# A change to a kernel

A Trainium2 kernel in raw Bass. Each change is traced through the code before it is run; then its result is given, and at the end why.

## The inputs

From the reference program:

~~~python
kernel_name = 'mk_adj_ffn_d1_adj_r2_be54ae'
_drawn_inputs = setup_inputs
def setup_inputs(seed: int=0):
    np.random.seed(seed)
    _w = jnp.asarray
    def _rec_inputs():
        import jax
        import jax.numpy as jnp
        _gk = jax.random.key(seed)
        x = -0.000125 + 0.9999 * jax.random.normal(jax.random.fold_in(_gk, 1), (16, 512, 256), jnp.float32)
        _a = jax.random.bernoulli(jax.random.fold_in(_gk, 2), 0.015625, (512, 512))
        _a = jnp.logical_or(_a, jnp.swapaxes(_a, -1, -2))
        _a = jnp.logical_or(_a, jnp.eye(512, dtype=bool))
        _af = _a.astype(jnp.float32)
        adj = _af
        return (x, adj)
    x, adj = _rec_inputs()
    def _L0_gnn_setup():
        import jax, jax.numpy as jnp
        import numpy as np
        ALPHA = 0.2
        key = jax.random.key(seed)
        k0, k1, k2, k3 = jax.random.split(key, 4)
        B, N, C, F = (64, 512, 256, 256)
        x = jax.random.normal(k0, (B, N, C), dtype=jnp.float32)
        W = jax.random.normal(k1, (C, F), dtype=jnp.float32) * (1.414 / np.sqrt(C + F))
        a = jax.random.normal(k2, (2 * F, 1), dtype=jnp.float32) * (1.414 / np.sqrt(2 * F + 1))
        beta = jnp.ones((1,), dtype=jnp.float32)
        mask = (jax.random.uniform(k3, (N, N)) < 0.3).astype(jnp.float32)
        return {'x': x, 'W': W, 'a': a, 'beta': beta, 'mask': mask}
    _L0_gnn_all = _L0_gnn_setup()
    _L0_gnn_in = {k: v for k, v in _L0_gnn_all.items() if k in ('W', 'a', 'beta')}
    del _L0_gnn_all
    def _L0_ffn_setup():
        import jax, jax.numpy as jnp
        import numpy as np
        B, S, D, DFF, E, K = (4, 1024, 256, 512, 8, 2)
        key = jax.random.key(seed)
        ks = jax.random.split(key, 5)
        x = jax.random.normal(ks[0], (B, S, D), dtype=jnp.float32)
        Wg = jax.random.normal(ks[1], (D, E), dtype=jnp.float32) * 0.02
        bg = jnp.zeros((E,), dtype=jnp.float32)
        W1 = jax.random.normal(ks[2], (E, D, 2 * DFF), dtype=jnp.float32) * 0.02
        b1 = jnp.zeros((E, 2 * DFF), dtype=jnp.float32)
        W2 = jax.random.normal(ks[3], (E, DFF, D), dtype=jnp.float32) * 0.02
        b2 = jnp.zeros((E, D), dtype=jnp.float32)
        return {'x': x, 'Wg': Wg, 'bg': bg, 'W1': W1, 'b1': b1, 'W2': W2, 'b2': b2}
    _L0_ffn_all = _L0_ffn_setup()
    _L0_ffn_in = {k: v for k, v in _L0_ffn_all.items() if k in ('Wg', 'bg', 'W1', 'b1', 'W2', 'b2')}
    del _L0_ffn_all
    return {'x': x, 'adj': adj, 'L0_gnn_W': _L0_gnn_in['W'], 'L0_gnn_a': _L0_gnn_in['a'], 'L0_gnn_beta': _L0_gnn_in['beta'], 'L0_ffn_Wg': _L0_ffn_in['Wg'], 'L0_ffn_bg': _L0_ffn_in['bg'], 'L0_ffn_W1': _L0_ffn_in['W1'], 'L0_ffn_b1': _L0_ffn_in['b1'], 'L0_ffn_W2': _L0_ffn_in['W2'], 'L0_ffn_b2': _L0_ffn_in['b2']}
def setup_inputs(seed=0):
    import zlib
    import numpy as np
    out = dict(_drawn_inputs(seed))
    spreads = {'L0_ffn_bg': (0.0, 0.301), 'L0_ffn_b1': (0.0, 0.8), 'L0_ffn_b2': (0.0, 0.1)}
    factors = {'L0_ffn_W1': 3.885, 'L0_ffn_W2': 3.853}
    for name, (base, spread) in spreads.items():
        noise = np.random.default_rng([zlib.crc32(name.encode()), seed]).standard_normal(out[name].shape)
        drawn = base * np.exp(spread * noise) if base else spread * noise
        out[name] = jnp.asarray(drawn.astype(out[name].dtype))
    for name, factor in factors.items():
        out[name] = (out[name] * factor).astype(out[name].dtype)
    return out
~~~

## The kernel

This version passes the check below. Parts that the changes do not touch are left out, as marked.

~~~python
from contextlib import ExitStack
import concourse.bass as bass
# ... lines 3 to 8 stand in the diff
ALU = mybir.AluOpType
ACT = mybir.ActivationFunctionType
AX = mybir.AxisListType.X
P = 128
T = 256
JT = T // P
# ... lines 15 to 19 left out
def wait(eng, semaphore, value):
    if not isinstance(value, int) or value >= 1:
        eng.wait_ge(semaphore, value)
def build_gat_moe(nc, x, adj, gW, ga, gbeta, Wg, bg, W1, b1, W2, b2, out):
    B, N, C = x.shape
    NI = N // P
    KC = C // P
    E = Wg.shape[1]
    DFF = W2.shape[1]
    FA = DFF // P
# ... lines 30 to 32 left out
    TOK = B * N
    NT = 2 * TOK // T + E - 1
    R = TOK + T
    NCH = E * KC
    assert NCH == B and KC == 2 and KF == 2 * KC and NT % 2 == 1
    x_v = x.rearrange("b (p n) c -> b p n c", n=NI)
# ... lines 39 to 54 stand in the diff
        for d in shape[1:]:
            size *= d
        t = nc.alloc_sbuf_tensor_at(name, list(shape), dt, offset=at[0])
        at[0] += (size + 31) // 32 * 32
        assert at[0] <= nc.sbuf_usable_end, (name, at[0])
        return t
    w1h = sb("w1h", [P, E * KC, H1], F16)
    w1l = sb("w1l", [P, E * KC, H1], F16)
    w2h = sb("w2h", [P, E * KF, C], F16)
    w2l = sb("w2l", [P, E * KF, C], F16)
# ... lines 65 to 71 stand in the diff
    ones16 = sb("ones16", [P, P], BF16)
    idf = sb("idf", [P, P], F32)
    phase = at[0]
    wst1 = sb("wst1", [P, H1], F32)
    wst2 = sb("wst2", [P, KC, C], F32)
    xt = [sb(f"xt{i}", [P, NI, C], F32) for i in range(2)]
    xn = sb("xn", [P, NI, C], F32)
    xT = sb("xT", [P, KC, N], F32)
    tokc = [sb(f"tokc{i}", [P, NI], F32) for i in range(2)]
# ... lines 81 to 84 left out
    wx = sb("wx", [P, KC, C + 1], F32)
    av = sb("av", [P, 2 * C], F32)
# ... lines 87 to 89 left out
    bgb = sb("bgb", [P, NI, E], F32)
    wg = sb("wg", [P, KC, E], F32)
    iota2 = sb("iota2", [P, 2 * NI, E], F32)
# ... lines 93 to 99 stand in the diff
    ez = sb("ez", [P, NI, C], F32)
    at_s = [sb(f"at_s{i}", [P, N], F32) for i in range(2)]
    em = [sb(f"em{i}", [P, N], F32) for i in range(2)]
# ... lines 103 to 107 left out
    mv2 = sb("mv2", [P, NI, 2], F32)
# ... lines 109 to 112 left out
    rs2 = sb("rs2", [P, NI], F32)
# ... lines 114 to 118 left out
    mx = sb("mx", [P, NI, E], F32)
    ix = sb("ix", [P, NI, E], U32)
    ixf = sb("ixf", [P, 2, NI], F32)
# ... lines 122 to 126 left out
    slot = [sb(f"slot{i}", [P, 2 * NI], I32) for i in range(2)]
    at[0] = phase
    cnt = sb("cnt", [P, E], F32)
    cnti = sb("cnti", [P, E], I32)
    cntp = sb("cntp", [P, E], I32)
    nti = sb("nti", [P, E], I32)
# ... lines 133 to 135 left out
    ge = sb("ge", [P, NT, E], F32)
    gn = sb("gn", [P, NT, E], F32)
    ex = sb("ex", [P, NT], F32)
    stt = sb("stt", [P, NT], F32)
# ... lines 140 to 146 stand in the diff
    ah = [sb(f"ah{i}", [P, KF, T], F16) for i in range(2)]
    al = [sb(f"al{i}", [P, KF, T], F16) for i in range(2)]
    ys = [sb(f"ys{i}", [P, JT, C], F32) for i in range(2)]
    tok = [sb(f"tok{i}", [P, JT], I32) for i in range(2)]
    wden = sb("wden", [P, JT], F32)
    wsel = sb("wsel", [P, JT], F32)
    winv = sb("winv", [P, JT], F32)
    wrow = [sb(f"wrow{i}", [P, JT], F32) for i in range(2)]
    with ExitStack() as ctx:
        bank = [ctx.enter_context(nc.psum_tensor(f"bank{i}", [P, 512], F32)) for i in range(8)]
        gate_ps = bank[3][:, 0:NI * E]
        rank_ps = bank[7][:, C:C + NI * E], bank[4][:, 0:NI * E]
        def sem(name):
            return ctx.enter_context(nc.semaphore(name))
# ... lines 161 to 167 left out
        scattered = [sem(f"scattered{i}") for i in range(2)]
# ... lines 169 to 199 left out
        ln2_st = sem("ln2_st")
        ln2_mv = sem("ln2_mv")
# ... lines 202 to 207 stand in the diff
        lg_done = sem("lg_done")
        mx_done = sem("mx_done")
# ... lines 210 to 219 left out
        d_done = sem("d_done")
        ed_done = sem("ed_done")
# ... lines 222 to 225 left out
        tb = sem("tb")
        table = sem("table")
# ... lines 228 to 236 stand in the diff
        ah_done = sem("ah_done")
        al_done = sem("al_done")
# ... lines 239 to 245 left out
        adj_nat = [xr[i][:, :, :].rearrange("p n c -> p (n c)").rearrange("p (n j) -> p n j", j=N) for i in range(2)]
# ... lines 247 to 249 left out
        def graph_steps(eng, step, tail=0):
# ... lines 251 to 254 left out
            with eng.Fori(3, (B - tail) // 2) as j:
# ... lines 256 to 262 left out
        def next_graph(G):
# ... lines 264 to 266 left out
            return (q + s, 1 - s) if not isinstance(q, int) or 2 * q + s + 1 < B else None
# ... lines 268 to 270 left out
        def _(sp):
            sp.dma_start(xt[0][:, :, :], x_v[0]).then_inc(x_in[0], 16)
            sp.dma_start(av[:, :], ga.rearrange("f o -> (f o)").partition_broadcast(P)).then_inc(gnn_in, 16)
            def more_constants():
                for i in range(2):
                    sp.dma_start(adj_nat[i], adj_v[:, 2 * i:2 * i + 2, :]).then_inc(adj_in, 16)
                sp.dma_start(wg[:, :, :], Wg.rearrange("(k p) e -> p k e", p=P)).then_inc(rest_in, 16)
                for n in range(NI):
                    sp.dma_start(bgb[:, n, :], bg.partition_broadcast(P)).then_inc(rest_in, 16)
                sp.dma_start(b1n[:, :], b1.rearrange("e (m p) -> (e m) p", p=P)).then_inc(rest_in, 16)
                sp.dma_start(b2b[:, :, :], b2.rearrange("e c -> (e c)").partition_broadcast(P)).then_inc(rest_in, 16)
# ... lines 282 to 288 stand in the diff
                    b = 2 * q + s
                    if not isinstance(b, int) or b + 1 < B:
                        wait(sp, xn_done, NI * b)
                        sp.dma_start(xt[1 - s][:, :, :], x_v[b + 1]).then_inc(x_in[1 - s], 16)
                    wait(sp, wlo_done, 2 * b)
                    sp.dma_start(wst1[:, :], W1_v[b]).then_inc(w_in, 16)
                    sp.dma_start(wst2[:, :, :], W2_v[b]).then_inc(w_in, 16)
                    if isinstance(b, int) and b == 0:
                        more_constants()
                    if isinstance(b, int) and b == 1:
                        padding()
                if G[3]:
                    q, s = G[3]
                    b = 2 * q + s
                    sp.wait_ge(x1_done, b + 1)
                    sp.dma_start(x1_v[b], xr[s][:, :, :]).then_inc(x1_out[s], 16)
                if G[1]:
                    q, s = G[1]
                    b = 2 * q + s
                    if not isinstance(q, int) or q >= 1:
                        sp.wait_ge(x1_out[s], 16 * q)
                        sp.wait_ge(xn2_done, (b - 1) * NI)
                    else:
                        sp.wait_ge(masked, 2)
                    sp.dma_start(xr[s][:, :, :], x_v[b]).then_inc(xr_in[s], 16)
            graph_steps(sp, step, tail=2)
            sp.wait_ge(table, 1)
            for e in range(E):
                c_e = sp.value_load(cnti[0:1, e:e + 1], min_val=0, max_val=TOK)
                sp.dma_start(tile_of(rows_d[bass.ds(c_e + e * R, T), :]), pad[:, :, :]).then_inc(zdone, 16)
            sp.wait_ge(zdone, 16 * (E + 2))
            for s in range(2):
                sp.wait_ge(scattered[s], 16 * 2 * NI * (B // 2))
# ... lines 322 to 337 stand in the diff
            sp.wait_ge(added[1], 16 * JT * (NT // 2))
        @block.gpsimd
        def _(pool):
# ... lines 341 to 344 left out
            pool.iota(iota2[:, :, :], pattern=[[0, 2 * NI], [1, E]], base=0, channel_multiplier=0, allow_small_or_imprecise_dtypes=True).then_inc(onesd, 1)
            for s in range(2):
# ... lines 347 to 353 stand in the diff
                b = 2 * q + s
                pool.wait_ge(ln1_mv, NI * b + NI)
                pool.nop(nofuse=True)
                pool.tensor_scalar(ve1[:, :], mv1[:, :, 1], 1.0, EPS, ALU.mult, ALU.add).then_inc(ve1_done, 1)
# ... lines 358 to 363 left out
            for n in range(NI):
                src = adj_nat[n // 2][:, n % 2, :].rearrange("p (q m) -> p m q", m=NI)
                i_ = pool.tensor_scalar(mask[:, n, :].rearrange("p (m q) -> p m q", m=NI), src, 1.0, 1.0, ALU.mult, ALU.mult)
# ... lines 367 to 373 stand in the diff
            def step(G):
                if G[1]:
# ... lines 376 to 381 left out
                    pool.tensor_scalar(zb[s][:, :, :], hs[s][:, :, 0:C], betat[:, 0:1], -1.0, ALU.mult, ALU.add).then_inc(bh_done, 1)
                if G[3]:
# ... lines 384 to 387 left out
                    pool.tensor_scalar(ve2[:, :], mv2[:, :, 1], EPS, 1.0 / (SX * SX), ALU.add, ALU.mult).then_inc(ve2_done, 1)
                    pool.wait_ge(ve2_done, b + 1)
                    wait(pool, xn2_done, NI * b)
                    pool.tensor_tensor(rs2[:, :], ve2[:, :], halfs[:, :], ALU.pow).then_inc(rs2_done, 1)
                if G[0]:
# ... lines 393 to 396 left out
                    pool.tensor_scalar(wst1[:, :], wst1[:, :], SW, 1.0, ALU.mult, ALU.mult).then_inc(wsc_done, 1)
                    pool.tensor_scalar(wst2[:, :, :], wst2[:, :, :], SW, 1.0, ALU.mult, ALU.mult).then_inc(wsc_done, 1)
                if next_graph(G) and not G[4] and G[1]:
                    rstd1(*next_graph(G))
                if G[0]:
# ... lines 402 to 405 left out
                    pool.tensor_tensor(w1l[:, b, :], wst1[:, :], w1h[:, b, :], ALU.subtract).then_inc(wlo_done, 1)
                    pool.tensor_tensor(w2l[:, bass.ds(b * KC, KC), :], wst2[:, :, :], w2h[:, bass.ds(b * KC, KC), :], ALU.subtract).then_inc(wlo_done, 1)
                if next_graph(G) and G[4]:
                    rstd1(*next_graph(G))
                if G[4]:
# ... lines 411 to 424 stand in the diff
                wait(pool, added[1 - s], 16 * JT * before)
                pool.nop(nofuse=True)
                for j in range(JT):
                    pool.indirect_dma_start(
                        out=acc_d, out_offset=bass.IndirectOffsetOnAxis(ap=tok[s][:, j:j + 1], axis=0),
                        in_=ys[s][:, j, :], in_offset=None, compute_op=ALU.add).then_inc(added[s], 16)
# ... lines 431 to 434 left out
            with pool.Fori(1, (NT - 1) // 2) as j:
                add(2 * j, 0, j)
                add(2 * j + 1, 1, j + 1)
            add(NT - 1, 0, NT // 2)
        @block.tensor
        def _(pe):
# ... lines 441 to 461 left out
            def transpose_x(front):
# ... lines 463 to 465 left out
                for k in range(KC):
                    wait(pe, x2T_sb, KC * (b - 4) + k + 1)
                    for n in range(NI):
                        i_ = pe.transpose(bank[k][:, n * P:(n + 1) * P], xn[:, n, k * P:(k + 1) * P], idf[:, :])
                    i_.then_inc(t1_done, 1)
            def project(front, n0):
# ... lines 472 to 474 left out
                for n in range(n0, n0 + 2):
# ... lines 476 to 478 left out
                    for k in range(KC):
                        i_ = pe.matmul(bank[3 + n % 2][:, 0:C + 1], xT[:, k, n * P:(n + 1) * P], wx[:, k, :],
                                       start=(k == 0), stop=(k == KC - 1))
                    i_.then_inc(h_ps, 1)
            def spread_s2(front):
# ... lines 484 to 487 left out
                for k in range(KC):
                    i_ = pe.matmul(bank[2][:, :], wa2r[:, k, :], xT[:, k, :], start=(k == 0), stop=(k == KC - 1))
                i_.then_inc(s2_ps, 1)
            def transpose_p(mid, i):
# ... lines 492 to 495 left out
                for j in range(NI):
                    i_ = pe.transpose(bank[5 + i % 2][:, j * P:(j + 1) * P], pb[i % 2][:, j * P:(j + 1) * P], idf[:, :])
                i_.then_inc(pt_ps, 1)
            def attend(mid, i):
# ... lines 500 to 503 left out
                for j in range(NI):
                    i_ = pe.matmul(bank[7][:, 0:C], pT[i % 2][:, j, :], hs[s][:, j, 0:C],
                                   start=(j == 0), stop=(j == NI - 1))
                i_.then_inc(att_ps, 1)
            def transpose_x1(back):
                q, s = back
                b = 2 * q + s
                pe.wait_ge(xn2_done, NI * b + NI)
# ... lines 512 to 518 stand in the diff
                b = 2 * q + s
                pe.wait_ge(x2T_sb, KC * b + KC)
                if isinstance(b, int) and b == 0:
                    pe.wait_ge(rest_in, 16 * REST)
                pe.wait_ge(h_sb, min(NI * (b + 4), NI * B) if isinstance(b, int) else NI * (b + 4))
                for n in range(NI):
                    for k in range(KC):
                        i_ = pe.matmul(gate_ps[:, n * E:(n + 1) * E], x2T[:, k, n * P:(n + 1) * P], wg[:, k, :],
                                       start=(k == 0), stop=(k == KC - 1))
                i_.then_inc(gate_done, 1)
            def ranks(back, ps):
# ... lines 530 to 532 left out
                if isinstance(b, int) and b == 0:
# ... lines 534 to 536 left out
                if ps is rank_ps[0]:
                    pe.wait_ge(z_done, min(NI * (b + 2) + 3, NI * B) if isinstance(b, int) else NI * (b + 2) + 3)
# ... lines 539 to 545 left out
            pe.wait_ge(wa_done, 5)
            graph_steps(pe, step)
            pe.wait_ge(rest_in, 16 * REST)
# ... lines 549 to 563 stand in the diff
                        o = bank[2 + m][:, half * T:(half + 1) * T]
                        f = (half * FA + m) * P
                        terms = [(w1h, 0, 0), (w1h, 0, 1), (w1l, 0, 0)]
                        n_ = 0
                        for w, _, h in terms:
                            for k in range(KC):
                                i_ = pe.matmul(o, w[:, e * KC + k, f:f + P], xsT[s][:, h * KC + k, :],
                                               start=(n_ == 0), stop=(n_ == 3 * KC - 1))
                                n_ += 1
                    i_.then_inc(ag_ps, 1)
            def results(t, s, e):
                pe.wait_ge(al_done, FA * t + FA)
                wait(pe, yb_done, t - 1)
                for j in range(JT):
                    n_ = 0
                    for k in range(KF):
                        for a, w in ((ah, w2h), (ah, w2l), (al, w2h)):
                            i_ = pe.matmul(bank[6 + s][:, j * C:(j + 1) * C], a[s][:, k, j * P:(j + 1) * P],
                                           w[:, e * KF + k, :], start=(n_ == 0), stop=(n_ == 3 * KF - 1))
                            n_ += 1
                i_.then_inc(y_ps, 1)
# ... lines 585 to 613 stand in the diff
            sc.dma_start(wx[:, :, 0:C], gW.rearrange("(k p) f -> p k f", p=P)).then_inc(gnn_in, 16)
            sc.dma_start(betat[:, :], gbeta.partition_broadcast(P)).then_inc(gnn_in, 16)
            def step(G):
                for t in range(NI):
# ... lines 618 to 622 left out
                        plus_s1(G[0], 0)
                    if m := tile_at(G, t, 2):
# ... lines 625 to 634 stand in the diff
                        q, s = G[0]
                        b = 2 * q + s
                        for k in range(KC):
                            sc.wait_ge(t1_done, KC * b + k + 1)
                            wait(sc, s2_ps, b)
                            act_(xT[:, k, :], bank[k][:, :], ACT.Copy).then_inc(xT_sb, 1)
                    if t == 3 and G[2]:
                        q, s = G[2]
                        b = 2 * q + s
                        sc.wait_ge(z_done, NI * b + NI)
                        wait(sc, x1_done, b)
                        act_(ez[:, :, :], zb[s][:, :, :], ACT.Exp, bias=onesf[:, 0:1]).then_inc(ez_done, 1)
                    if t == 3 and G[3]:
                        q, s = G[3]
                        b = 2 * q + s
                        for k in range(KC):
                            sc.wait_ge(t2_done, KC * b + k + 1)
                            wait(sc, gate_done, b)
                            act_(x2T[:, k, :], bank[k][:, :], ACT.Copy).then_inc(x2T_sb, 1)
                    if t >= 2 and G[0]:
                        q, s = G[0]
                        b = 2 * q + s
                        for n in range(2 * t - 4, 2 * t - 2):
                            sc.wait_ge(h_ps, NI * b + n + 1)
                            if n == 0:
                                wait(sc, att_ps, NI * (b - 1))
                                wait(sc, bh_done, b - 1)
                            act_(hs[s][:, n, :], bank[3 + n % 2][:, 0:C + 1], ACT.Copy).then_inc(h_sb, 1)
            def normalise(q, s):
                b = 2 * q + s
                sc.wait_ge(nm1_done, b + 1)
                wait(sc, t1_done, KC * b)
                for n in range(NI):
                    act_(xn[:, n, :], xt[s][:, n, :], ACT.Identity, bias=nm1[:, n:n + 1], scale=rs1[:, n:n + 1]).then_inc(xn_done, 1)
            def whi(b):
                sc.wait_ge(w_in, 32 * b + 32)
                sc.nop(nofuse=True)
                act_(w1h[:, b, :], wst1[:, :], ACT.Copy, scale=SW).then_inc(whi_done, 1)
                act_(w2h[:, bass.ds(b * KC, KC), :], wst2[:, :, :], ACT.Copy, scale=SW).then_inc(whi_done, 1)
            def plus_s1(mid, i):
# ... lines 675 to 677 left out
                sc.wait_ge(s2_ps, b + 1)
                sc.wait_ge(h_sb, NI * b + i + 1)
                wait(sc, em_done, g - 1)
                act_(at_s[i % 2][:, :], bank[2][:, :], ACT.Identity, bias=hs[s][:, i, C:C + 1]).then_inc(a_done, 1)
            def probs(mid, i):
                q, s = mid
                g = NI * (2 * q + s) + i
                sc.wait_ge(nm_done, g + 1)
                wait(sc, ri_done, g - 3)
                wait(sc, pt_ps, g - 1)
                act_(pb[i % 2][:, :], em[i % 2][:, :], ACT.Exp, bias=nmax[:, i % 2, :], accum_out=rsum[:, i, :]).then_inc(p_done, 1)
            def probs_t(mid, i):
                q, s = mid
                g = NI * (2 * q + s) + i
                sc.wait_ge(pt_ps, g + 1)
                wait(sc, att_ps, g - 1)
                act_(pT[i % 2][:, :, :], bank[5 + i % 2][:, :].rearrange("p (j r) -> p j r", j=NI), ACT.Copy).then_inc(pt_sb, 1)
            sc.wait_ge(onesd, 1)
            act_(warm[:, :], warm[:, :], ACT.Exp)
            graph_steps(sc, step)
# ... lines 698 to 708 stand in the diff
                    wait(sc, act_done, FA * t + m - 1)
# ... lines 710 to 717 stand in the diff
            def high(t, s, m):
                sc.wait_ge(act_done, FA * t + m + 1)
# ... lines 720 to 732 stand in the diff
                b = 2 * q + s
                ve.wait_ge(x_in[s], 16 * q + 16)
# ... lines 735 to 745 left out
            for k in range(KC):
                ve.tensor_tensor_reduce(ez[:, k, :], wx[:, k, 0:C], av[:, 0:C], 1.0, 0.0, ALU.mult, ALU.add, wx[:, k, C:C + 1]).then_inc(wa_done, 1)
                ve.tensor_tensor_reduce(ez[:, 2 + k, :], wx[:, k, 0:C], av[:, C:2 * C], 1.0, 0.0, ALU.mult, ALU.add, wa2[:, k:k + 1]).then_inc(wa_done, 1)
            ve.wait_ge(wa_done, 4)
            ve.wait_ge(onesd, 5)
            for k in range(KC):
                i_ = ve.tensor_scalar(wa2r[:, k, :], onesf[:, :], wa2[:, k:k + 1], None, ALU.mult)
            i_.then_inc(wa_done, 1)
            def step(G):
                for t in range(NI):
# ... lines 756 to 787 left out
                    if t == 0 and G[3]:
                        moments2_end(*G[3])
# ... lines 790 to 795 stand in the diff
                        q, s = G[2]
                        b = 2 * q + s
                        ve.wait_ge(xr_in[s], 16 * q + 16)
                        ve.wait_ge(z_done, NI * b + NI)
                        ve.scalar_tensor_tensor(xr[s][:, :, :], zb[s][:, :, :], -1.0, xr[s][:, :, :], ALU.max, ALU.add).then_inc(rl_done, 1)
            def shift(q, s):
                b = 2 * q + s
                ve.wait_ge(rs1_done, b + 1)
                wait(ve, xn_done, NI * b)
                ve.scalar_tensor_tensor(nm1[:, :], mv1[:, :, 0], -1.0, rs1[:, :], ALU.mult, ALU.mult).then_inc(nm1_done, 1)
# ... lines 806 to 815 stand in the diff
                ve.wait_ge(rl_done, b + 1)
                ve.scalar_tensor_tensor(xr[s][:, :, :], ez[:, :, :], 1.0, xr[s][:, :, :], ALU.min, ALU.add).then_inc(x1_done, 1)
            def moments2(q, s):
# ... lines 819 to 821 left out
                for n in range(NI):
                    ve.bn_stats(st2[:, n, :], xr[s][:, n, :]).then_inc(ln2_st, 1)
            def moments2_end(q, s):
                ve.wait_ge(ln2_st, NI * (2 * q + s) + NI)
                ve.nop(nofuse=True)
                for n in range(NI):
                    ve.bn_aggr(mv2[:, n, :], st2[:, n, :]).then_inc(ln2_mv, 1)
            def leaky(mid, i):
# ... lines 830 to 832 left out
                ve.scalar_tensor_tensor(at_s[i % 2][:, :], at_s[i % 2][:, :], ALPHA, at_s[i % 2][:, :], ALU.mult, ALU.max).then_inc(lr_done, 1)
            def scores(mid, i):
# ... lines 835 to 837 left out
                if isinstance(g, int) and g < NI:
# ... lines 839 to 841 left out
                ve.tensor_tensor_reduce(em[i % 2][:, :], at_s[i % 2][:, :], mask[:, i, :], 1.0, -3.0e38, ALU.mult, ALU.max, rmax[:, i % 2, :]).then_inc(em_done, 1)
            def attended(mid, i):
# ... lines 844 to 852 left out
                ve.scalar_tensor_tensor(zb[s][:, i, :], bank[7][:, 0:C], rinv[:, i % 2, :],
                                        zb[s][:, i, :], ALU.mult, ALU.add).then_inc(z_done, 1)
            def negate(mid, i):
# ... lines 856 to 858 left out
                ve.tensor_scalar(nmax[:, i % 2, :], rmax[:, i % 2, :], -1.0, None, ALU.mult).then_inc(nm_done, 1)
            def logits(back):
                q, s = back
                b = 2 * q + s
                if isinstance(b, int) and b == 0:
                    ve.wait_ge(rest_in, 16 * REST)
                ve.wait_ge(gate_done, b + 1)
                ve.scalar_tensor_tensor(lg[:, :, :], gate_ps.rearrange("p (n e) -> p n e", e=E), 1.0 / SX, bgb[:, :, :], ALU.mult, ALU.add).then_inc(lg_done, 1)
            def maxima(back):
# ... lines 868 to 870 left out
                for n in range(NI):
                    ve.max(mx[:, n, :], lg[:, n, :]).then_inc(mx_done, 1)
            def experts(back):
                q, s = back
                b = 2 * q + s
                ve.wait_ge(mx_done, NI * b + NI)
# ... lines 877 to 883 stand in the diff
                ve.wait_ge(ix_done, NI * b + NI)
                ve.tensor_copy(ixf[:, :, :], ix[:, :, 0:2].rearrange("p n k -> p k n")).then_inc(ixf_done, 1)
            def one_hots(back):
# ... lines 887 to 889 left out
                ve.tensor_tensor(oh[:, :, :], iota2[:, :, :], ixf[:, :, :].rearrange("p k n -> p (k n)").unsqueeze(2).broadcast_to((P, 2 * NI, E)), ALU.is_equal).then_inc(oh_done, 1)
# ... lines 891 to 896 left out
            def ranked(back, ps):
# ... lines 898 to 902 left out
                if ps is rank_ps[0]:
                    ve.wait_ge(att_ps, min(NI * (b + 3), NI * B) if isinstance(b, int) else NI * (b + 3))
                for k in range(2):
                    i_ = ve.tensor_tensor(rk[:, k * NI:(k + 1) * NI, :], oh[:, k * NI:(k + 1) * NI, :],
                                          ps.rearrange("p (n e) -> p n e", e=E), ALU.mult)
                i_.then_inc(rk_done, 1)
            def slots(back):
                q, s = back
                b = 2 * q + s
                ve.wait_ge(rk_done, b + 1)
# ... lines 913 to 920 stand in the diff
                ve.scalar_tensor_tensor(slot[s][:, :], ixf[:, :, :].rearrange("p k n -> p (k n)"), float(R), rkr[:, :], ALU.mult, ALU.add).then_inc(slot_done, 1)
            ve.wait_ge(consts, 2)
            ve.tensor_copy(ones16[:, :], onesf[:, :])
            ve.tensor_copy(tri[:, :], trif[:, :]).then_inc(wa_done, 1)
            graph_steps(ve, step, tail=2)
            n_ = 0
            def then(i_):
                nonlocal n_
                i_.then_inc(tb, 1)
# ... lines 930 to 932 left out
            then(ve.tensor_copy(cnt[:, :], bank[2][:, 0:E]))
            ve.tensor_copy(cnti[:, :], cnt[:, :]).then_inc(table, 1)
            ve.memset(one8[:, :], 1.0)
            then(ve.tensor_scalar(cntp[:, :], cnt[:, :], float(T - 1), None, ALU.add))
            then(ve.tensor_scalar(nti[:, :], cntp[:, :], T.bit_length() - 1, None, ALU.logical_shift_right))
            then(ve.tensor_copy(ntf[:, :], nti[:, :]))
            then(ve.tensor_tensor_scan(ends[:, :], one8[:, :], ntf[:, :], 0.0, ALU.mult, ALU.add))
            then(ve.tensor_tensor(ge[:, :, :], s_io[:, :].unsqueeze(2).broadcast_to((P, NT, E)), ends[:, :].unsqueeze(1).broadcast_to((P, NT, E)), ALU.is_ge))
            ve.tensor_reduce(ex[:, :], ge[:, :, :], AX, ALU.add)
            then(ve.tensor_tensor(gn[:, :, :], ge[:, :, :], ntf[:, :].unsqueeze(1).broadcast_to((P, NT, E)), ALU.mult))
            then(ve.tensor_reduce(stt[:, :], gn[:, :, :], AX, ALU.add))
            ve.tensor_scalar(tabe[:, :], ex[:, :], float(E - 1), None, ALU.min)
            then(ve.tensor_tensor(srow[:, :], s_io[:, :], stt[:, :], ALU.subtract))
            then(ve.tensor_scalar(srow[:, :], srow[:, :], float(T), None, ALU.mult))
            then(ve.scalar_tensor_tensor(srow[:, :], ex[:, :], float(R), srow[:, :], ALU.mult, ALU.add))
            then(ve.tensor_scalar(tabr[:, :], srow[:, :], float(E * R), None, ALU.min))
            ve.nop().then_inc(table, 2)
            ve.wait_ge(b1t_ps, 1)
# ... lines 951 to 961 stand in the diff
                    wait(ve, ah_done, FA * t + m - 1)
# ... lines 963 to 976 stand in the diff
                ve.wait_ge(wm, 3 * t + 2)
                ve.reciprocal(winv[:, :], wden[:, :]).then_inc(wm, 1)
                ve.wait_ge(wm, 3 * t + 3)
                ve.tensor_tensor(wrow[s][:, :], wsel[:, :], winv[:, :], ALU.mult).then_inc(wrow_done, 1)
            def added_before(t, s):
                return 16 * JT * ((t - s) // 2) if isinstance(t, int) else t * (8 * JT) - 8 * JT * s
            def low(t, s, m):
                ve.wait_ge(ah_done, FA * t + m + 1)
                ve.wait_ge(act_done, FA * t + m + 1)
                ve.scalar_tensor_tensor(al[s][:, m, :], act[m % 2][:, :], SA / (SX * SW), ah[s][:, m, :], ALU.mult, ALU.subtract).then_inc(al_done, 1)
            def result(t, s):
                e = ve.value_load(tabe[0:1, bass.ds(t, 1)], min_val=0, max_val=E - 1)
                ve.wait_ge(y_ps, t + 1)
                wait(ve, added[s], added_before(t, s))
                ve.scalar_tensor_tensor(ys[s][:, :, :], bank[6 + s][:, :].rearrange("p (j c) -> p j c", j=JT), 1.0 / (SA * SW),
                                        b2b[:, bass.ds(e, 1), :].broadcast_to((P, JT, C)), ALU.mult, ALU.add).then_inc(yb_done, 1)
                ve.wait_ge(yb_done, t + 1)
                ve.wait_ge(wrow_done, t + 1)
# ... lines 995 to 1001 stand in the diff
            tile(2, 0)
            result(1, 1)
            tile(3, 1)
            result(2, 0)
            with ve.Fori(2, (NT - 1) // 2) as j:
                tile(2 * j, 0)
# ... lines 1008 to 1014 stand in the diff
_OUT = (16, 512, 256)
def kernel(**inputs):
# ... lines 1017 to 1022 left out
    for name in _INS:
        a = _np.ascontiguousarray(inputs[name])
        arrays[f"in_{name}_dram"] = a
        args.append(nc.dram_tensor(f"in_{name}_dram", a.shape, _mybir.dt.from_np(a.dtype), kind="ExternalInput").ap())
    b, n, c = _OUT
    args.append(nc.dram_tensor("out_dram", (b * n + T, c), _mybir.dt.float32, kind="ExternalOutput").ap())
    build_gat_moe(nc, *args)
    r = _run(nc, [arrays], core_ids=[0])
    return r.results[0]["out_dram"][:b * n].reshape(_OUT)
~~~

## The check

Each version is built for the chip and then run in the instruction-level simulator with its race detector on. The run must end, and the outputs must be finite and agree with the reference within bounds. A version can fail by a data race, a semaphore race, a deadlock, NaN or inf, wrong values, a read of memory that it has not written, or a refusal by the build. The simulator fills memory that was never written with NaN and refuses most reads of bytes that still belong to an earlier tile. The race detector takes semaphore waits and drains, with what follows from them, as order. Queue order serves between TensorE's matmuls and transposes, except in the row-tile case below; on another engine it does not order a compute instruction's write after an earlier compute instruction's read, whatever the distance. It also counts as data races, when nothing orders them, two engines on one PSUM bank and 32-partition quadrant, reads included; two matmuls from different row tiles of one tiling mode into one bank and quadrant; and two Pool instructions in which different Q7 cores both read or both write the same 16 partitions, the cores being counted from each operand's start partition. A wait on an engine's compute instruction covers its earlier compute instructions. Most reads of SBUF or PSUM bytes last written under another tensor's name are refused, padding included.

## Change 1, to the kernel above

~~~diff
--- before.py
+++ after.py
@@ -3,6 +3,7 @@
 from concourse import mybir
 F32 = mybir.dt.float32
 F16 = mybir.dt.float16
+I16 = mybir.dt.int16
 BF16 = mybir.dt.bfloat16
 I32 = mybir.dt.int32
 U32 = mybir.dt.uint32
@@ -39,16 +40,18 @@
     adj_v = adj.rearrange("(p n) j -> p n j", n=NI)
     W1_v = W1.rearrange("e (k p) f -> (e k) p f", p=P)
     W2_v = W2.rearrange("e (a k p) c -> (e a) p k c", p=P, k=KC)
-    RW = C + 4
-    TOKEN, ED, E0 = C, C + 1, C + 2
-    rows_d = nc.dram_tensor("expert_rows", (E * R + T, RW), F32, kind="Internal").ap()
+    RW = 2 * C + 8
+    META = 2 * C
+    TOKEN, ED, E0 = 0, 1, 2
+    rows_d = nc.dram_tensor("expert_rows", (E * R + T, RW), I16, kind="Internal").ap()
     acc_d = out
     assert out.shape[0] == TOK + T
     x1_v = acc_d[0:TOK, :].rearrange("(b p n) c -> b p n c", p=P, n=NI)
     def tile_of(rows):
         return rows.rearrange("(p j) c -> p j c", j=JT)
     def meta(t, k, dt=F32):
-        return t[:, :, k:k + 1].bitcast(dt)[:, :, 0]
+        o = t.shape[2] - 8 + 2 * k
+        return t[:, :, o:o + 2].bitcast(dt)[:, :, 0]
     at = [(nc.sbuf_base + 31) // 32 * 32]
     def sb(name, shape, dt):
         size = mybir.dt.size(dt)
@@ -65,7 +68,7 @@
     b1T = sb("b1T", [P, E * MT], F32)
     b1S = sb("b1S", [P, E * MT], F32)
     b2b = sb("b2b", [P, E, C], F32)
-    pad = sb("pad", [P, JT, RW], F32)
+    pad = sb("pad", [P, JT, RW], I16)
     s_io = sb("s_io", [P, NT], F32)
     macc = sb("macc", [P, E], BF16)
     warm = sb("warm", [P, 1], F32)
@@ -93,7 +96,8 @@
     halfs = sb("halfs", [P, NI], F32)
     mask = sb("mask", [P, NI, N], F32)
     xr = [sb(f"xr{i}", [P, NI, C], F32) for i in range(2)]
-    xn2 = [sb(f"xn2{i}", [P, NI, RW], F32) for i in range(2)]
+    xn2 = sb("xn2", [P, NI, C], F32)
+    rows = [sb(f"rows{i}", [P, NI, RW], I16) for i in range(2)]
     x2T = sb("x2T", [P, KC, N], F32)
     hs = [sb(f"hs{i}", [P, NI, C + 1], F32) for i in range(2)]
     zb = [sb(f"zb{i}", [P, NI, C], F32) for i in range(2)]
@@ -140,7 +144,7 @@
     srow = sb("srow", [P, NT], F32)
     tabe = sb("tabe", [P, NT], I32)
     tabr = sb("tabr", [P, NT], I32)
-    xs = [sb(f"xs{i}", [P, JT, RW], F32) for i in range(2)]
+    xs = [sb(f"xs{i}", [P, JT, RW - META], I16) for i in range(2)]
     xsT = [sb(f"xsT{i}", [P, 2 * KC, T], F16) for i in range(2)]
     sil = [sb(f"sil{i}", [P, T], F32) for i in range(2)]
     act = [sb(f"act{i}", [P, T], F32) for i in range(2)]
@@ -202,6 +206,8 @@
         ve2_done = sem("ve2_done")
         rs2_done = sem("rs2_done")
         xn2_done = sem("xn2_done")
+        hi_done = sem("hi_done")
+        lo_done = sem("lo_done")
         t2_done = sem("t2_done")
         x2T_sb = sem("x2T_sb")
         gate_done = sem("gate_done")
@@ -228,9 +234,7 @@
         zdone = sem("zdone")
         padc = sem("padc")
         xs_in = [sem(f"xs_in{i}") for i in range(2)]
-        xst_ps = sem("xst_ps")
-        xhi_done = sem("xhi_done")
-        xlo_done = sem("xlo_done")
+        xst_in = [sem(f"xst_in{i}") for i in range(2)]
         ag_ps = sem("ag_ps")
         sil_done = sem("sil_done")
         act_done = sem("act_done")
@@ -282,7 +286,7 @@
             def padding():
                 sp.wait_ge(padc, 3)
                 sp.dma_start(tile_of(rows_d[E * R:E * R + T, :]), pad[:, :, :]).then_inc(zdone, 16)
-                sp.dma_start(tile_of(acc_d[TOK:TOK + T, :]), pad[:, :, 0:C]).then_inc(zdone, 16)
+                sp.dma_start(tile_of(acc_d[TOK:TOK + T, :]), pad[:, :, 0:2 * C].bitcast(F32)).then_inc(zdone, 16)
             def step(G):
                 if G[0]:
                     q, s = G[0]
@@ -322,16 +326,18 @@
                 sp.wait_ge(x1_out[s], 16 * (B // 2))
             def load_rows(t, s):
                 r = sp.value_load(tabr[0:1, bass.ds(t, 1)], min_val=0, max_val=E * R)
-                sp.dma_start(xs[s][:, :, :], tile_of(rows_d[bass.ds(r, T), :])).then_inc(xs_in[s], 16)
+                for c in range(2 * KC):
+                    sp.dma_start(xsT[s][:, c, :].bitcast(I16), rows_d[bass.ds(r, T), c * P:(c + 1) * P], transpose=True).then_inc(xst_in[s], 16)
+                sp.dma_start(xs[s][:, :, :], rows_d[bass.ds(r, T), META:RW].rearrange("(j p) c -> p j c", p=P)).then_inc(xs_in[s], 16)
             sp.wait_ge(table, 3)
             load_rows(0, 0)
             load_rows(1, 1)
             with sp.Fori(0, (NT - 3) // 2) as j:
                 for s in range(2):
-                    sp.wait_ge(xst_ps, 2 * j + s + 1)
+                    sp.wait_ge(ag_ps, FA * (2 * j + s + 1))
                     sp.wait_ge(wrow_done, 2 * j + s + 1)
                     load_rows(2 * j + s + 2, s)
-            sp.wait_ge(xst_ps, NT - 2)
+            sp.wait_ge(ag_ps, FA * (NT - 2))
             sp.wait_ge(wrow_done, NT - 2)
             load_rows(NT - 1, 0)
             sp.wait_ge(added[0], 16 * JT * ((NT + 1) // 2))
@@ -347,7 +353,7 @@
                 pool.iota(tokc[s][:, :], pattern=[[1, NI]], base=s * N, channel_multiplier=NI, allow_small_or_imprecise_dtypes=True)
             pool.iota(s_io[:, :], pattern=[[1, NT]], base=0, channel_multiplier=0, allow_small_or_imprecise_dtypes=True).then_inc(onesd, 1)
             for s in range(2):
-                pool.memset(xn2[s][:, :, C:RW], 0.0)
+                pool.memset(rows[s][:, :, META:RW], 0)
             pool.wait_ge(onesd, 5)
             pool.affine_select(idf[:, :], onesf[:, :], pattern=[[-1, P]], compare_op=ALU.is_equal, fill=0.0, base=0, channel_multiplier=1).then_inc(consts, 1)
             def rstd1(q, s):
@@ -367,7 +373,7 @@
                 if n % 2:
                     i_.then_inc(masked, 1)
             rstd1(0, 1)
-            pool.memset(pad[:, :, :], 0.0).then_inc(padc, 1)
+            pool.memset(pad[:, :, :], 0).then_inc(padc, 1)
             pool.wait_ge(padc, 1)
             pool.iota(meta(pad, TOKEN, I32), pattern=[[1, JT]], base=TOK, channel_multiplier=JT).then_inc(padc, 2)
             pool.wait_ge(gnn_in, 16 * 3)
@@ -411,14 +417,15 @@
                     q, s = G[4]
                     b = 2 * q + s
                     pool.wait_ge(slot_done, b + 1)
-                    pool.wait_ge(xn2_done, NI * b + NI)
+                    pool.wait_ge(hi_done, b + 1)
+                    pool.wait_ge(lo_done, b + 1)
                     pool.wait_ge(ed_done, b + 1)
                     pool.nop(nofuse=True)
                     for k in range(2):
                         for n in range(NI):
                             pool.indirect_dma_start(
                                 out=rows_d, out_offset=bass.IndirectOffsetOnAxis(ap=slot[s][:, k * NI + n:k * NI + n + 1], axis=0),
-                                in_=xn2[s][:, n, :], in_offset=None).then_inc(scattered[s], 16)
+                                in_=rows[s][:, n, :], in_offset=None).then_inc(scattered[s], 16)
             graph_steps(pool, step, tail=2)
             def add(t, s, before):
                 pool.wait_ge(y_sb, t + 1)
@@ -512,7 +519,7 @@
                 for k in range(KC):
                     pe.wait_ge(xT_sb, min(KC * (b + 3) + k + 1, KC * B) if isinstance(b, int) else KC * (b + 3) + k + 1)
                     for n in range(NI):
-                        i_ = pe.transpose(bank[k][:, n * P:(n + 1) * P], xn2[s][:, n, k * P:(k + 1) * P], idf[:, :])
+                        i_ = pe.transpose(bank[k][:, n * P:(n + 1) * P], xn2[:, n, k * P:(k + 1) * P], idf[:, :])
                     i_.then_inc(t2_done, 1)
             def gate(back):
                 q, s = back
@@ -549,15 +556,8 @@
             pe.transpose(bank[6][:, 0:E * MT], b1n[:, :], idf[0:E * MT, 0:E * MT]).then_inc(b1t_ps, 1)
             pe.wait_ge(macc_done, B)
             pe.matmul(bank[2][:, 0:E], ones16[:, :], macc[:, :], start=True, stop=True).then_inc(cnt_ps, 1)
-            def transpose_rows(t, s):
-                pe.wait_ge(xs_in[s], 16 * ((t - s) // 2 + 1) if isinstance(t, int) else t * 8 + (16 - 8 * s))
-                wait(pe, xlo_done, t - 1)
-                for k in range(KC):
-                    for j in range(JT):
-                        i_ = pe.transpose(bank[s][:, (k * JT + j) * P:(k * JT + j + 1) * P], xs[s][:, j, k * P:(k + 1) * P], idf[:, :])
-                i_.then_inc(xst_ps, 1)
             def hidden(t, s, e):
-                pe.wait_ge(xlo_done, t + 1)
+                pe.wait_ge(xst_in[s], 16 * KC * (t - s) + 32 * KC)
                 for m in range(FA):
                     wait(pe, act_done, FA * t - FA + m + 1 if not isinstance(t, int) or t > 0 else 0)
                     for half in range(2):
@@ -585,29 +585,17 @@
             def expert(t):
                 return pe.value_load(tabe[0:1, bass.ds(t, 1)], min_val=0, max_val=E - 1)
             pe.wait_ge(table, 3)
-            transpose_rows(0, 0)
             hidden(0, 0, expert(0))
-            transpose_rows(1, 1)
             hidden(1, 1, expert(1))
-            transpose_rows(2, 0)
             results(0, 0, expert(0))
             hidden(2, 0, expert(2))
-            transpose_rows(3, 1)
             results(1, 1, expert(1))
-            with pe.Fori(1, (NT - 3) // 2) as j:
+            with pe.Fori(1, (NT - 1) // 2) as j:
                 hidden(2 * j + 1, 1, expert(2 * j + 1))
-                transpose_rows(2 * j + 2, 0)
                 results(2 * j, 0, expert(2 * j))
                 hidden(2 * j + 2, 0, expert(2 * j + 2))
-                transpose_rows(2 * j + 3, 1)
                 results(2 * j + 1, 1, expert(2 * j + 1))
-            t = NT - 3
-            hidden(t + 1, 1, expert(t + 1))
-            transpose_rows(t + 2, 0)
-            results(t, 0, expert(t))
-            hidden(t + 2, 0, expert(t + 2))
-            results(t + 1, 1, expert(t + 1))
-            results(t + 2, 0, expert(t + 2))
+            results(NT - 1, 0, expert(NT - 1))
         @block.scalar
         def _(sc):
             act_ = nc.scalar.activation
@@ -625,10 +613,16 @@
                         probs_t(*m)
                     if t == 0 and G[0]:
                         normalise(*G[0])
+                    if t == 0 and G[4]:
+                        q, s = G[4]
+                        b = 2 * q + s
+                        sc.wait_ge(xn2_done, NI * b + NI)
+                        wait(sc, scattered[s], 16 * 2 * NI * q)
+                        act_(rows[s][:, :, 0:C].bitcast(F16), xn2[:, :, :], ACT.Copy).then_inc(hi_done, 1)
                     if t == 1 and G[4]:
                         q, s = G[4]
                         sc.wait_ge(d_done, 2 * q + s + 1)
-                        act_(meta(xn2[s], ED), meta(xn2[s], ED), ACT.Exp).then_inc(ed_done, 1)
+                        act_(meta(rows[s], ED), meta(rows[s], ED), ACT.Exp).then_inc(ed_done, 1)
                     if t == (1 if G[4] else 2) and G[0]:
                         whi(2 * G[0][0] + G[0][1])
                     if t == 1 and G[0]:
@@ -698,11 +692,7 @@
             act_(warm[:, :], warm[:, :], ACT.Silu)
             sc.wait_ge(table, 3)
             sc.wait_ge(b1t_sb, 2)
-            def rows_high(t, s):
-                sc.wait_ge(xst_ps, t + 1)
-                wait(sc, ag_ps, FA * (t - 1))
-                act_(xsT[s][:, 0:KC, :].rearrange("p c r -> p (c r)"), bank[s][:, :], ACT.Copy).then_inc(xhi_done, 1)
-            def tile(t, s, more=True):
+            def tile(t, s):
                 e = sc.value_load(tabe[0:1, bass.ds(t, 1)], min_val=0, max_val=E - 1)
                 for m in range(FA):
                     sc.wait_ge(ag_ps, FA * t + m + 1)
@@ -710,8 +700,6 @@
                     sc.nop(nofuse=True)
                     act_(sil[m % 2][:, :], bank[2 + m][:, 0:T], ACT.Silu, bias=b1T[:, bass.ds(e * MT + m, 1)],
                          scale=1.0 / (SX * SW)).then_inc(sil_done, 1)
-                    if m == FA - 1 and more:
-                        rows_high(t + 1, 1 - s)
                     if m >= 1:
                         high(t, s, m - 1)
                 high(t, s, FA - 1)
@@ -720,13 +708,12 @@
                 if m == 0:
                     wait(sc, y_ps, t - 1)
                 act_(ah[s][:, m, :], act[m % 2][:, :], ACT.Copy, scale=SA / (SX * SW)).then_inc(ah_done, 1)
-            rows_high(0, 0)
             tile(0, 0)
             tile(1, 1)
             with sc.Fori(1, (NT - 1) // 2) as j:
                 tile(2 * j, 0)
                 tile(2 * j + 1, 1)
-            tile(NT - 1, 0, more=False)
+            tile(NT - 1, 0)
         @block.vector
         def _(ve):
             def moments1(q, s):
@@ -790,6 +777,7 @@
                     if t == 1 and G[4]:
                         one_hots(G[4])
                         chosen(G[4])
+                        low_halves(*G[4])
                     if t == 2 and G[3]:
                         normalise_x1(*G[3])
                     if t == 3 and G[2]:
@@ -806,10 +794,16 @@
             def normalise_x1(q, s):
                 b = 2 * q + s
                 ve.wait_ge(rs2_done, b + 1)
-                wait(ve, t2_done, KC * (b - 1))
-                wait(ve, scattered[s], 16 * 2 * NI * q)
+                wait(ve, t2_done, KC * b)
+                wait(ve, hi_done, b)
+                wait(ve, lo_done, b)
                 for n in range(NI):
-                    ve.tensor_scalar(xn2[s][:, n, 0:C], xr[s][:, n, :], mv2[:, n, 0:1], rs2[:, n:n + 1], ALU.subtract, ALU.mult).then_inc(xn2_done, 1)
+                    ve.tensor_scalar(xn2[:, n, :], xr[s][:, n, :], mv2[:, n, 0:1], rs2[:, n:n + 1], ALU.subtract, ALU.mult).then_inc(xn2_done, 1)
+            def low_halves(q, s):
+                b = 2 * q + s
+                ve.wait_ge(hi_done, b + 1)
+                ve.wait_ge(xn2_done, NI * b + NI)
+                ve.tensor_tensor(rows[s][:, :, C:2 * C].bitcast(F16), xn2[:, :, :], rows[s][:, :, 0:C].bitcast(F16), ALU.subtract).then_inc(lo_done, 1)
             def x1(q, s):
                 b = 2 * q + s
                 ve.wait_ge(ez_done, b + 1)
@@ -877,7 +871,7 @@
                 ve.nop(nofuse=True)
                 for n in range(NI):
                     ve.max_index(ix[:, n, :], mx[:, n, :], lg[:, n, :]).then_inc(ix_done, 1)
-                ve.tensor_tensor(meta(xn2[s], ED), mx[:, :, 1], mx[:, :, 0], ALU.subtract).then_inc(d_done, 1)
+                ve.tensor_tensor(meta(rows[s], ED), mx[:, :, 1], mx[:, :, 0], ALU.subtract).then_inc(d_done, 1)
             def choices(back):
                 q, s = back
                 b = 2 * q + s
@@ -913,8 +907,8 @@
                 ve.tensor_reduce(rkr[:, :], rk[:, :, :], AX, ALU.add).then_inc(rkr_done, 1)
                 ve.wait_ge(msum_done, b + 1)
                 ve.tensor_tensor(macc[:, :], macc[:, :], msum[:, :], ALU.add).then_inc(macc_done, 1)
-                ve.tensor_copy(meta(xn2[s], TOKEN, I32), tokc[s][:, :])
-                ve.tensor_copy(meta(xn2[s], E0), ixf[:, 0, :])
+                ve.tensor_copy(meta(rows[s], TOKEN, I32), tokc[s][:, :])
+                ve.tensor_copy(meta(rows[s], E0), ixf[:, 0, :])
                 ve.tensor_scalar(tokc[s][:, :], tokc[s][:, :], float(2 * N), None, ALU.add)
                 ve.wait_ge(rkr_done, b + 1)
                 wait(ve, scattered[s], 16 * 2 * NI * q)
@@ -951,11 +945,7 @@
             ve.tensor_copy(b1T[:, :], bank[6][:, 0:E * MT]).then_inc(b1t_sb, 1)
             ve.tensor_scalar(b1S[:, :], bank[6][:, 0:E * MT], SX * SW, None, ALU.mult).then_inc(b1t_sb, 1)
             ve.wait_ge(b1t_sb, 2)
-            def rows_low(t, s):
-                ve.wait_ge(xhi_done, t + 1)
-                wait(ve, ag_ps, FA * (t - 1))
-                ve.tensor_tensor(xsT[s][:, KC:2 * KC, :].rearrange("p c r -> p (c r)"), bank[s][:, :], xsT[s][:, 0:KC, :].rearrange("p c r -> p (c r)"), ALU.subtract).then_inc(xlo_done, 1)
-            def tile(t, s, more=True):
+            def tile(t, s):
                 e = ve.value_load(tabe[0:1, bass.ds(t, 1)], min_val=0, max_val=E - 1)
                 for m in range(FA):
                     ve.wait_ge(sil_done, FA * t + m + 1)
@@ -963,14 +953,13 @@
                     wait(ve, al_done, FA * t + m - 1)
                     ve.scalar_tensor_tensor(act[m % 2][:, :], bank[2 + m][:, T:2 * T], b1S[:, bass.ds(e * MT + FA + m, 1)],
                                             sil[m % 2][:, :], ALU.add, ALU.mult).then_inc(act_done, 1)
-                    if m == FA - 1 and more:
-                        rows_low(t + 1, 1 - s)
                     if m >= 1:
                         low(t, s, m - 1)
                 low(t, s, FA - 1)
                 row_weights(t, s)
             def row_weights(t, s):
                 wait(ve, added[s], added_before(t, s))
+                ve.wait_ge(xs_in[s], 8 * (t - s) + 16)
                 ve.tensor_copy(tok[s][:, :], meta(xs[s], TOKEN, I32))
                 ve.tensor_scalar(wden[:, :], meta(xs[s], ED), 1.0, None, ALU.add).then_inc(wm, 1)
                 ve.scalar_tensor_tensor(wsel[:, :], meta(xs[s], E0), ex[:, bass.ds(t, 1)], meta(xs[s], ED), ALU.is_equal, ALU.max).then_inc(wm, 1)
@@ -995,7 +984,6 @@
                 for j in range(JT):
                     i_ = ve.tensor_scalar(ys[s][:, j, :], ys[s][:, j, :], wrow[s][:, j:j + 1], None, ALU.mult)
                 i_.then_inc(y_sb, 1)
-            rows_low(0, 0)
             tile(0, 0)
             tile(1, 1)
             result(0, 0)
@@ -1008,7 +996,7 @@
                 result(2 * j - 1, 1)
                 tile(2 * j + 1, 1)
                 result(2 * j, 0)
-            tile(NT - 1, 0, more=False)
+            tile(NT - 1, 0)
             result(NT - 2, 1)
             result(NT - 1, 0)
 _INS = ['x', 'adj', 'L0_gnn_W', 'L0_gnn_a', 'L0_gnn_beta', 'L0_ffn_Wg', 'L0_ffn_bg', 'L0_ffn_W1', 'L0_ffn_b1', 'L0_ffn_W2', 'L0_ffn_b2']
~~~

### Trace

1. The hunks in order.
- `I16` is added. `RW` = 520 int16, `META` = 512, and `rows_d` is I16. `meta` takes two int16 as one 4-byte value.
- `pad` becomes I16. `xn2` becomes one buffer, `rows[0..1]` are new, and `xs` shrinks to 8 int16 per row.
- Semaphores: `hi_done`, `lo_done`, `xst_in[0..1]` in; `xst_ps`, `xhi_done`, `xlo_done` out.
- SP: `padding` bitcasts, `load_rows` does four DMA transposes plus a meta load, and the reuse waits move to `ag_ps`.
- Pool: memsets of `rows` meta and `pad`; scatters read `rows[s]` after `hi_done`, `lo_done`.
- PE: `transpose_rows` removed, `hidden` waits `xst_in`, the loop is longer by one.
- ScalarE: `rows_high` removed, high halves at t == 0, ED exp on `rows`.
- VectorE: `rows_low` removed, `low_halves` added, `normalise_x1` loses its `scattered` wait, meta writes go to `rows`, `row_weights` waits `xs_in`.

2. Shapes of `meta`. For `rows`, o = 520 - 8 + 2k, byte 1024 + 4k in a row of 1040 bytes. For `xs`, o = 2k in a row of 16 bytes. All are multiples of 4. Slot 3 of the metadata is filled by `pool.memset(rows[s][:, :, META:RW], 0)`. `pad[:, :, 0:2 * C].bitcast(F32)` is [P, 2, 256], matching the destination, and TOKEN lies beyond it.

3. Does the row order agree? A transposed column is the row number, so `ah` column j*P+p is row j*P+p. The meta load uses `"(j p) c -> p j c"`, the same row. Pad rows were written with p*2+j, but each carries its own token, so tokens in any 256 consecutive rows stay distinct. The scatter-add keeps unique indices.

4. Is every row read written? Expert e has its count of scattered rows, then `T` pad rows from `c_e`, and the last block is filled by `padding`. `zdone` still reaches 16 * (E + 2), and SP waits for both `scattered` totals. That covers the source of the transposes.

5. Transpose legality. Source [256, 128] of 2-byte elements, destination [128, 256] in SBUF; slices start at c * 512 bytes in a 32-byte-aligned tensor. Only SP issues transposes, so the Trainium skill's DMA warning on two transposing streams is not met. That page lists bf16 and fp16 as the dtypes; int16 is 2-byte as well, and the refusal of int16 is not stated. Some doubt stays here, as it does for a register offset in the source.

6. Counts of `xst_in`. Each load adds 4 * 16 = 64. t=0 waits 64; t=1, s=1 waits 64; t=2 waits 16*2*2+64 = 128; t=70 waits 2304 = 36*64. `xs_in` waits 8*(t-s)+16: 16, 16, 32, and 576 at t=70. These are full totals, so no partial completion can meet them.

7. Reuse of `xsT`. Loading t=2 waits `ag_ps` 4 and `wrow_done` 1; t=3 waits 8 and 2; t=70 waits `FA * 69` = 276. The last matmul of each hidden tile raises `ag_ps`, so the readers have finished. Meta readers precede `wrow` on VectorE, which that wait covers.

8. PE loop. NT = 64 + 7 = 71. `pe.Fori(1, 35)` runs j = 1..34: hidden 3, results 2, hidden 4, results 3, up to hidden 69, results 68, hidden 70, results 69; then results 70. Every tile appears once. VectorE runs tile(t), then result(t-1). `row_weights(2)` needs adds of tile 0, whose `result(0, 0)` was issued before tile 2. No cycle appears.

9. Single `xn2`. Graph b is normalised at t == 2 of the step with G[3] = b. Its readers are PE's transposes, ScalarE's high copy in the next step at t == 0, and `low_halves` at t == 1. The next writer waits `t2_done` KC*b, `hi_done` b, `lo_done` b. For b = 1 that is 2, 1, 1, all of graph 0. The single buffer is safe and does not deadlock, since `low_halves` comes before `normalise_x1` in one step.

10. `rows[s]` data halves. The high copy waits `scattered[s], 16 * 2 * NI * q`; for b=2 that is 128, all eight scatters of graph 0. `low_halves` waits `hi_done`, so it inherits this. TOKEN and E0 are written in `slots`, after `low_halves`, so they inherit it too.

11. What of ED? `experts` writes `meta(rows[s], ED)` on VectorE with only `mx_done` and a nop in front. Formerly `normalise_x1(b)` waited `scattered[s]` for graph b-2 on this engine, before `experts(b)`. That wait is gone. The engine's remaining `scattered` wait is in `slots`, later for graph b, and `slots(b-1)` waited for the other parity, graph b-3.

12. Can another chain supply the order for b=2? `normalise_x1(2)` waits `hi_done` 2, the copy of graph 1, whose own wait was `scattered[1]` at 0. `logits` waits `gate_done` 3, which PE raises after `x2T_sb` and `h_sb`; both come from ScalarE at t == 3 of the step before the high copy of graph 2. `rs2_done` follows the Pool instruction that issued the scatter, and issue is not completion of the DMA. None of these reaches the completion of graph 0's scatters.

13. One chain remains. VectorE could wait for a ScalarE instruction placed after `hi` of graph b, such as `plus_s1` at t == 1, before it calls `experts(b)`. The call site is left out. The printed code puts `one_hots` at t == 1 and `ED` exp on ScalarE at t == 1, so `experts` belongs at t == 0 or early in t == 1. At t == 0 the high copy comes after `probs_t` and `normalise`, so waits on these do not cover it. The ED write would then be unordered with a scatter reading the same bytes.

14. Space. `xn2` plus `rows` is 4096 + 8320 = 12416 against 8320, so 4096 more. Weights and the persistent tensors come to 110208 bytes; the printed phase tensors with the unseen ones estimated come near 101800. The sum is about 212000 of about 212,800, and the exact figure rests on left-out lines. It probably fits, with little room.

15. Later-phase overlays. `xsT` lies over the old `xt` area and is written only after `table` 3 and the `scattered` totals; those readers ended long before.

16. Weighing. The tile phase, counts and values hold. The fault likeliest to be met is the ED write in `experts`, whose only guard against the scatter two graphs earlier was moved to ScalarE. It is certain if `experts` runs at t == 0, absent if a later ScalarE signal precedes it. Smaller risks are the int16 transpose and the tight space. The forecast is a data race on `rows[s]`, with moderate confidence.

Verdict before the run: it fails with a data race (chance of passing: 45 in 100).

### Result

The version failed with a data race.

~~~text
RaceCondition: Single-core race (core 0)
WRITE(rows0_87) without proper synchronization with prior op READ(rows0_87) that updates scattered0 to 80, but this WRITE only waited on scattered0 >= 0. The prior op is SDMA packets on SWDGE queue 0 (qPoolDynamic) engines 0,1,2,3,4,5,6,7,8,9,10,11,12,13,14,15 (#4 on engine 0).
Prior Instruction I-831 :  PL DMACopy out=[dt.int16@expert_rows_set:[[520, 67840], [1, 520]]] in=[dt.int16@rows0_87_set:[[2080, 128], [1, 520]], dt.int32@slot0_125_set+4:[[8, 128], [1, 1]], R[Pool_last_index_829]] queue=qPoolDynamic mode=Copy oob_is_err=True cce_op=AluOpType.bypass single_packet=False ant_dge_precooked=False  update:S[scattered0]+=16
Current Instruction I-5578 : DVE TensorTensor out=[dt.float32@rows0_87_set+257:[[1040, 128], [260, 4]]] in=[dt.float32@mx_117_set+1:[[32, 128], [8, 4]], dt.float32@mx_117_set:[[32, 128], [8, 4]]] op=AluOpType.subtract  update:S[d_done]++1
~~~

## Trying a fix

Step 11 found it. `I-5578`, the ED write of `experts`, waited `scattered0 >= 0`; `I-831`, graph 0's k=1, n=0 scatter, still reads `rows0_87` and lifts the count to 80. The full guard of graph 2 is 16 * 2 * NI * 1 = 128, needed before this VectorE write.

~~~diff
--- before.py
+++ after.py
@@ -872,4 +872,5 @@
                 for n in range(NI):
                     ve.max_index(ix[:, n, :], mx[:, n, :], lg[:, n, :]).then_inc(ix_done, 1)
+                wait(ve, scattered[s], 16 * 2 * NI * q)
                 ve.tensor_tensor(meta(rows[s], ED), mx[:, :, 1], mx[:, :, 0], ALU.subtract).then_inc(d_done, 1)
             def choices(back):
~~~

The wait asks for all scatters of graph b-2 on this parity before ED is overwritten, and the later TOKEN and E0 writes inherit it. Graph b's own scatters wait for `slot_done` and `ed_done`, so the count cannot run ahead, and those of b-2 need nothing from this write, so no cycle appears. No space is added. The untested int16 transposes and the tile phase remain the main risk. Chance of passing: 78 in 100.

The patched version passed the check.

The run passed, so the one added line closes the race and no further fault stood behind it in the check; the patched version was not run on a chip. It cures the fault: the ED write now waits for the very reads it would overwrite, and the move to `rows` stays whole. It gives up the freedom to overwrite ED before those scatters end. The wait in `slots` of the same graph is now redundant, but harmless. No other printed write needs mending.

## Why change 1 failed

The deciding rule is in the Trainium skill's page "DMA: Bandwidth & Descriptors": the completion semaphore is the ordering that an author has, and only the full increment shows that a DMA is done. In the passing kernel `normalise_x1` held that wait on VectorE before `experts` wrote ED. The change put it on ScalarE, ahead of the high copy, and left VectorE only the one in `slots`, after the ED write.

A late scatter on a chip could carry graph 2's ED value into graph 0's rows, so a chip is exposed too; not run.

The trace in hindsight. Steps 11 and 12 decided it, and both hold: the `scattered` wait had left VectorE ahead of `experts`, and none of the chains listed there reaches the completion of graph 0's scatters.

Step 13 guessed the call site of `experts`, whose lines are left out; the failing run settles that no later ScalarE signal covers the write. Step 14 used an estimate for unseen tensors, and step 15 placed `xsT` over `xt` without an address sum. The patched version settles, for build and simulator, that the space suffices and that the int16 transpose doubted in step 5 is accepted; a chip was not run.

To carry over. When a buffer that a DMA reads is split or renamed and its reuse wait moves to another engine, list every engine that still writes any bytes of the new buffer, small metadata fields included, and find for each the completion wait that orders its first write of each reuse, whether it stands on that engine or is passed on by a semaphore from an engine that waited.
